# A change to a kernel

A Trainium2 kernel in Tile. Each change is traced through the code before it is run; then its result is given, and at the end why.

## The inputs

From the reference program:

~~~python
kernel_name = 'mk_hybrid_d1_jaxref_r8_52dbc0'
~~~

The reference program's inputs, by name, type and shape:

~~~text
L0_attn_a_x: float32 [4, 1024, 128]
L0_attn_a_Wq: float32 [128, 128]
L0_attn_a_Wk: float32 [128, 128]
L0_attn_a_Wv: float32 [128, 128]
L0_attn_a_Wo: float32 [128, 128]
L0_attn_b_ln_g: float32 [128]
L0_attn_b_ln_b: float32 [128]
L0_attn_b_W_in: float32 [128, 512]
L0_attn_b_conv_w: float32 [256, 4]
L0_attn_b_conv_b: float32 [256]
L0_attn_b_W_xp: float32 [256, 40]
L0_attn_b_W_dt: float32 [8, 256]
L0_attn_b_b_dt: float32 [256]
L0_attn_b_A_log: float32 [256, 16]
L0_attn_b_D_param: float32 [256]
L0_attn_b_W_out: float32 [256, 128]
L0_attn_b_res_scale: float32 [1]
L0_ffn_k0: bool [256, 512]
L0_ffn_k1: bool [512, 512]
L0_ffn_k2: bool [512, 128]
L0_ffn_s0: float32 []
L0_ffn_s1: float32 []
L0_ffn_s2: float32 []
~~~

## The kernel

This version passes the check below. Parts that the changes do not touch are left out, as marked.

~~~python
from contextlib import ExitStack, contextmanager
from itertools import chain
import concourse.bass as bass
import concourse.tile as tile
from concourse import bass_utils, mybir
from concourse._compat import with_exitstack
F32 = mybir.dt.float32
BF16 = mybir.dt.bfloat16
I32 = mybir.dt.int32
U8 = mybir.dt.uint8
F32R = mybir.dt.float32r
AF = mybir.ActivationFunctionType
ALU = mybir.AluOpType
AX = mybir.AxisListType
PSUM = bass.MemoryType.PSUM
P = 128
B, T, C = 4, 1024, 128
NP = B // 2
R = 64
NT = T // R
H, HD = 16, 8
W = 32
# ... lines 23 to 25 left out
FF = 512
E, N, DC, DR = 256, 16, 4, 8
NH = E // P
CH = 512
@with_exitstack
def hybrid_kernel(ctx: ExitStack, tc: tile.TileContext, x, Wq, Wk, Wv, Wo, ln_g, ln_b, W_in, conv_w,
# ... lines 32 to 34 left out
    class InOrder:
        def __init__(self, engine):
            self.engine = engine
# ... lines 38 to 42 left out
    ve, te, sc, gp = (InOrder(e) for e in (nc.vector, nc.tensor, nc.scalar, nc.gpsimd))
    const = ctx.enter_context(tc.tile_pool(name="const", bufs=1))
    xpool = ctx.enter_context(tc.tile_pool(name="xpool", bufs=1))
    small = ctx.enter_context(tc.tile_pool(name="small", bufs=4))
    dram = ctx.enter_context(tc.tile_pool(name="dram", bufs=1, space=bass.MemoryType.DRAM))
    pools = []
    def bank(name):
        return pools[-1].tile([P, CH], F32, tag="ps", name=name)
    @contextmanager
    def banks(n):
        with tc.tile_pool(name=f"psum{len(pools)}", bufs=n, space=PSUM) as pool:
            pools.append(pool)
            yield
            pools.pop()
    xs = []
    for bp in range(NP):
# ... lines 59 to 61 left out
        for bp in range(NP):
# ... lines 63 to 69 left out
    ident = const.tile([P, P], F32, name="ident")
# ... lines 71 to 73 left out
    spread = const.tile([P, N, P], BF16, name="spread")
    def tables():
        with tc.tile_pool(name="setup", bufs=1) as setup:
# ... lines 77 to 104 left out
    def ln_stats(src, name):
        st = small.tile([P, 4, 6], F32, tag="st", name=f"st_{name}")
        mv = small.tile([P, 4, 2], F32, tag="mv", name=f"mv_{name}")
        for i in range(4):
            ve.bn_stats(st[:, i, :], src[:, i, :])
            ve.bn_aggr(mv[:, i, :], st[:, i, :])
        rs = small.tile([P, 4], F32, tag="rs", name=f"rs_{name}")
        gp.tensor_scalar_add(rs, mv[:, :, 1:2].rearrange("p m o -> p (m o)"), EPS)
        gp.tensor_tensor(rs, rs, minus_half, ALU.pow)
        return mv, rs
    def ln_apply(dst, src, stats, name):
        mv, rs = stats
        nm = small.tile([P, 4], F32, tag="nm", name=f"nm_{name}")
        ve.scalar_tensor_tensor(nm, mv[:, :, 0:1].rearrange("p m o -> p (m o)"), -1.0, rs, ALU.mult, ALU.mult)
        for i in range(4):
            sc.activation(dst[:, i, :], src[:, i, :], AF.Identity, bias=nm[:, i : i + 1], scale=rs[:, i : i + 1])
    def attention(actx):
        wp = actx.enter_context(tc.tile_pool(name="attw", bufs=1))
        ap2 = actx.enter_context(tc.tile_pool(name="att2", bufs=2))
# ... lines 124 to 126 left out
        tiles = [(bp, m) for bp in range(NP) for m in range(NT)]
# ... lines 128 to 144 left out
        def weights_in():
            wt = spare("wt")
            for i in range(4):
                te.transpose(wt[:, i * C : (i + 1) * C], wsrc[i], ident)
            sc.copy(wqkv.rearrange("p i c -> p (i c)"), wt[:, : 3 * C])
            sc.copy(woT, wt[:, 3 * C :])
        rs = wp.tile([P, NP, NT], F32, name="rs_a")
        nm = wp.tile([P, NP, NT], F32, name="nm_a")
        def stats(bp, c):
            ms = slice(4 * c, 4 * c + 4)
            st = small.tile([P, 4, 6], F32, tag="sta", name=f"sta{bp}_{c}", bufs=2)
            mv = small.tile([P, 4, 2], F32, tag="mva", name=f"mva{bp}_{c}", bufs=2)
            for i in range(4):
                ve.bn_stats(st[:, i, :], xs[bp][:, 4 * c + i, :])
                ve.bn_aggr(mv[:, i, :], st[:, i, :])
            sd = small.tile([P, 4], F32, tag="sda", name=f"sda{bp}_{c}", bufs=2)
            sc.activation(sd, mv[:, :, 1:2].rearrange("p m o -> p (m o)"), AF.Sqrt, bias=eps_t)
            ve.reciprocal(rs[:, bp, ms], sd)
            ve.scalar_tensor_tensor(
                nm[:, bp, ms], mv[:, :, 0:1].rearrange("p m o -> p (m o)"), -1.0, rs[:, bp, ms], ALU.mult, ALU.mult
            )
        kv = [ap2.tile([P, NT, 2 * C], F32, name=f"kv{bp}", tag="kv") for bp in range(NP)]
        vS = [ap2.tile([P, C, NT], F32, name=f"vS{bp}", tag="vS") for bp in range(NP)]
        prep = {}
        def prep_steps(cc):
            bp, c = divmod(cc, NT // 4)
            xn = ap2.tile([P, 4, C], F32, name=f"xn{cc}", tag="xn")
            for i in range(4):
                m = 4 * c + i
                sc.activation(
                    xn[:, i, :], xs[bp][:, m, :], AF.Identity, bias=nm[:, bp, m : m + 1], scale=rs[:, bp, m : m + 1]
                )
            tp = spare(f"tp{cc}")
            for i in range(4):
                te.transpose(tp[:, i * P : (i + 1) * P], xn[:, i, :], ident)
            yield
            xnT = ap2.tile([P, CH], F32, name=f"xnT{cc}", tag="xnT")
            sc.copy(xnT, tp)
            pq, pk = spare(f"pq{cc}"), spare(f"pk{cc}")
            te.matmul(pq, wqkv[:, 0, :], xnT, start=True, stop=True)
            te.matmul(pk, wqkv[:, 1, :], xnT, start=True, stop=True)
            def project(i):
                pn = spare(f"pn{cc}_{i}")
                te.matmul(
                    pn[:, : 3 * C], xnT[:, i * P : (i + 1) * P], wqkv.rearrange("p i c -> p (i c)"),
# ... lines 190 to 192 left out
            qs = ap2.tile([P, 4, C], F32, name=f"qs{cc}", tag="qs")
            def keep_rows(i, pn):
                m = 4 * c + i
                sc.copy(qs[:, i], pn[:, :C])
                sc.copy(kv[bp][:, m], pn[:, C : 3 * C])
                sc.copy(vS[bp][:, :, m], pn[:, 2 * C : 3 * C])
            yield
            qT = ap3.tile([P, CH], F32, name=f"qT{cc}", tag="qT")
            sc.copy(qT, pq)
            kT = ap2.tile([P, CH], F32, name=f"kT{cc}", tag="kT")
            sc.copy(kT, pk)
            kx = kxs[cc % 2]
            for h in range(H):
                rows = slice(h * HD, (h + 1) * HD)
                nc.sync.dma_start(kx[rows, :, h % HB, :], kT[rows, :].rearrange("p (t x) -> p t x", t=4))
            for i0 in (0, 2):
                pn = project(i0), project(i0 + 1)
                yield
                keep_rows(i0, pn[0])
                keep_rows(i0 + 1, pn[1])
            vd = dram.tile([4, P, C], F32, name=f"vd{cc}")
            nc.sync.dma_start(vd.rearrange("t p c -> p t c"), kv[bp][:, 4 * c : 4 * c + 4, C:])
            vr = ap2.tile([P, 16, C], F32, name=f"vr{cc}", tag="vr")
# ... lines 216 to 220 left out
        S, E, rdens, win, prods, prodv, ew, psum, outs = ({} for _ in range(9))
        def scores(i):
            bp, m = tiles[i]
            qT, kx, _, _ = prep[i // 4]
# ... lines 225 to 227 left out
            for g in range(4):
                rows = slice(g * W, (g + 1) * W)
                for hf in range(2):
                    ch = slice(hf * 64, hf * 64 + 64)
                    heads = slice(hf * HB, (hf + 1) * HB)
                    q = qT[ch, q0 + g * W : q0 + (g + 1) * W]
                    te.matmul(
                        ps[rows, heads, 0, :], q, kx[ch, i % 4, :, g * W : (g + 1) * W], start=True, stop=True
                    )
                    if g % 2:
                        before = kx[ch, i % 4, :, (g - 1) * W : g * W]
                    elif m:
                        before = before_tile[ch, :, (g + 1) * W : (g + 2) * W]
                    else:
                        continue
                    te.matmul(ps[rows, heads, 1, :], q, before, start=True, stop=True)
            S[i] = ap2.tile([P, H, W + NT], F32, name=f"S{i}", tag="S")
            sc.copy(S[i][:, :, :W], ps[:, :, 0, :])
        def product(i):
            bp, m = tiles[i]
            if m:
                prods[i] = ap3.tile([P, NT - 1, C], F32, name=f"prod{i}", tag="prod")
                gp.tensor_tensor(
                    prods[i][:, :m], kv[bp][:, :m, :C],
                    prep[i // 4][2][:, i % 4 : i % 4 + 1, :].to_broadcast([P, m, C]), ALU.mult,
                )
        def softmax_scores(i):
            bp, m = tiles[i]
            n = W + m
            ps, s = psum.pop(("s", i)), S[i]
            if m:
                ve.copy_predicated(
                    s[:, :, :W], prev_mask.unsqueeze(1).to_broadcast([P, H, W]), ps[:, :, 1, :]
                )
                ve.tensor_reduce(
                    s[:, :, W:n].rearrange("p h m -> p m h"),
                    prods.pop(i)[:, :m].rearrange("p m (h d) -> p m h d", h=H), AX.X, ALU.add,
                )
            else:
                for g in range(4):
                    rows = slice(g * W, (g + 1) * W)
                    data = ps[rows, :, 1, :] if g % 2 else neg[rows].unsqueeze(2).to_broadcast([W, H, W])
                    ve.copy_predicated(
                        s[rows, :, :W], prev_mask[rows].unsqueeze(1).to_broadcast([W, H, W]), data
# ... lines 272 to 274 left out
            ve.tensor_tensor(s[:, :, :n], s[:, :, :n], mx.unsqueeze(2).to_broadcast([P, H, n]), ALU.subtract)
        def softmax_exp(i):
            n = W + tiles[i][1]
            E[i] = ap2.tile([P, H, W + NT], F32, name=f"E{i}", tag="E")
            sc.activation(E[i][:, :, :n], S.pop(i)[:, :, :n], AF.Exp, scale=SCALE)
        def softmax_sum(i):
            bp, m = tiles[i]
            n = W + m
            den = small.tile([P, H], F32, name=f"den{i}", tag="den")
            ve.tensor_reduce(den, E[i][:, :, :n], AX.X, ALU.add)
            rdens[i] = small.tile([P, H], F32, name=f"rden{i}", tag="rden")
            ve.reciprocal(rdens[i], den)
        def normalise(i):
            bp, m = tiles[i]
            n = W + m
            rden = rdens.pop(i)
            win[i] = ap2.tile([P, H, W], F32, name=f"ew{i}", tag="ew")
            gp.tensor_tensor(win[i], E[i][:, :, :W], rden.unsqueeze(2).to_broadcast([P, H, W]), ALU.mult)
            if m:
                er = E[i][:, :, W:n]
                gp.tensor_tensor(er, er, rden.unsqueeze(2).to_broadcast([P, H, m]), ALU.mult)
                prodv[i] = ap3.tile([P, C, NT - 1], F32, name=f"prodv{i}", tag="prod")
                gp.tensor_tensor(
                    prodv[i][:, :, :m].rearrange("p (h d) m -> p h d m", h=H),
                    vS[bp][:, :, :m].rearrange("p (h d) m -> p h d m", h=H),
                    er.unsqueeze(2).to_broadcast([P, H, HD, m]), ALU.mult,
                )
            del E[i]
        def weights(i):
            pt = spare(f"pt{i}")
            e = win.pop(i).rearrange("p h k -> p (h k)")
            for j in range(4):
                te.transpose(pt[:, j * P : (j + 1) * P], e[:, j * P : (j + 1) * P], ident)
            pt3 = pt.rearrange("p (a q) -> p a q", q=W)
            eo = ap2.tile([P, 16, W], F32, name=f"eo{i}", tag="eo")
            ve.tensor_tensor(eo, pt3, own_t.unsqueeze(1).to_broadcast([P, 16, W]), ALU.mult)
            ep = ap2.tile([P, 16, W], F32, name=f"ep{i}", tag="ep")
            if long(i):
                ve.tensor_tensor(ep, pt3, prev_t.unsqueeze(1).to_broadcast([P, 16, W]), ALU.mult)
            else:
                sc.copy(ep.rearrange("p a q -> p (a q)"), pt)
            ew[i] = eo, ep
        def long(i):
            return tiles[i][1] >= NT // 2
        def weights_before(i):
            if not long(i):
                eo, ep = ew[i]
                gp.tensor_sub(ep, ep, eo)
        def strided(i):
            bp, m = tiles[i]
            if m:
                outs[i] = ap2.tile([P, C], F32, name=f"or{i}", tag="or")
                ve.tensor_reduce(outs[i], prodv.pop(i)[:, :, :m], AX.X, ALU.add)
        def spread_values(i):
            vr = prep[i // 4][3]
            for a in range(4):
                rows = slice(a * W, (a + 1) * W)
                src = vr[rows, i % 4 * 4 : i % 4 * 4 + 4].rearrange("k g (j a d) -> k (g j) a d", j=4, d=HD)
                dst = vbs[i % 4][rows].rearrange("k g (j a d) -> k (g j) a d", j=4, d=HD)
                sc.copy(dst[:, :, a], src[:, :, a])
        def values(i):
            bp, m = tiles[i]
            eo, ep = (t.rearrange("p (j g) q -> p j g q", g=4) for t in ew.pop(i))
            vb, before = vbs[i % 4], vbs[(i - 1) % 4]
            pa = spare(f"pa{i}").rearrange("p (g j q) -> p g j q", g=4, j=4)
            for g in range(4):
                te.matmul(pa[:, g], vb[:, g], eo[:, :, g], start=g == 0, stop=False, skip_group_check=True)
            for g in range(4):
                if g % 2 or m:
                    te.matmul(
                        pa[:, g], vb[:, g - 1] if g % 2 else before[:, g + 1], ep[:, :, g],
# ... lines 346 to 348 left out
            for j in range(4):
                rows = slice(j * W, (j + 1) * W)
                sc.copy(oT[rows].rearrange("c (g q) -> c g q", g=4), pa[rows, :, j])
            orT = None
            if m:
                pot = spare(f"pot{i}")
                te.transpose(pot[:, :P], outs.pop(i), ident)
                orT = ap2.tile([P, P], F32, name=f"orT{i}", tag="orT")
                sc.copy(orT, pot[:, :P])
            outs[i] = oT, orT
        def project_out(i):
            bp, m = tiles[i]
            oT, orT = outs.pop(i)
            py = outs[i] = spare(f"py{i}")[:, :C]
            te.matmul(py, oT, woT, start=True, stop=orT is None)
            if orT is not None:
                te.matmul(py, orT, woT, start=False, stop=True)
        def residual(i):
            bp, m = tiles[i]
            ve.tensor_add(xs[bp][:, m, :], xs[bp][:, m, :], outs.pop(i))
        LEAD = 6
        preps = {}
        last = len(tiles)
        for i in range(-LEAD, last + 4):
            def at(k, stage):
                if 0 <= i + k < last:
                    stage(i + k)
            cc, step = divmod(i + LEAD, 4)
            if i < 0 and i + LEAD < NT // 4:
                for bp in range(NP):
                    stats(bp, i + LEAD)
# ... lines 380 to 386 left out
            at(-4, residual)
            at(-3, values)
            at(0, softmax_scores)
            at(1, scores)
            if step == 0 and cc < last // 4:
                preps[cc] = prep_steps(cc)
            for k in list(preps):
                next(preps[k], None)
            at(-2, spread_values)
            at(0, softmax_exp)
            at(-2, strided)
            at(-2, weights_before)
    with ExitStack() as actx:
        keep.append(True)
# ... lines 401 to 422 stand in the diff
                if w.may():
                    w.run()
    fw = ctx.enter_context(tc.tile_pool(name="ffnw", bufs=1))
    fx = ctx.enter_context(tc.tile_pool(name="ffnx", bufs=2))
    with tc.tile_pool(name="kload", bufs=1) as kl:
        k0s = kl.tile([P, 2, FF], U8, name="k0s")
        nc.gpsimd.dma_start(k0s, k0.rearrange("(i p) f -> p i f", p=P))
        k1s = kl.tile([P, 4, FF], U8, name="k1s")
        nc.gpsimd.dma_start(k1s, k1.rearrange("(i p) f -> p i f", p=P))
        k2s = kl.tile([P, 4, C], U8, name="k2s")
        nc.gpsimd.dma_start(k2s, k2.rearrange("(i p) f -> p i f", p=P))
        scal = fw.tile([P, 4], F32, name="scal")
        for i, s in enumerate((s0, s1, s2, res_scale)):
            nc.gpsimd.dma_start(scal[:, i : i + 1], s.partition_broadcast(P))
# ... lines 437 to 439 left out
        ve.tensor_single_scalar(below, scal[:, 0:2], 0.0, op=ALU.is_lt)
        ve.tensor_sub(sign, sign, below)
        total = fw.tile([P, 1], F32, name="total")
        ve.tensor_mul(below, scal[:, 0:2], sign)
        ve.tensor_scalar_mul(below, below, 2.0)
        ve.tensor_mul(total, below[:, 0:1], below[:, 1:2])
        ve.tensor_mul(total, total, scal[:, 2:3])
        twice = fw.tile([P, 2], F32, name="twice")
        ve.tensor_scalar_mul(twice, sign, 2.0)
        w0 = fw.tile([P, FF], F32R, name="w0")
        diff = kl.tile([P, FF], F32, name="diff")
        ve.tensor_sub(diff, k0s[:, 0], k0s[:, 1])
        ve.tensor_scalar_mul(w0, diff, twice[:, 0:1])
        w1 = fw.tile([P, 4, FF], F32R, name="w1")
# ... lines 454 to 538 stand in the diff
        return t
    g_t, b_t = vec("ln_g", ln_g, 1), vec("ln_b", ln_b, 1)
    cb_t, bdt_t, dp_t = vec("cb", conv_b, NH), vec("bdt", b_dt, NH), vec("dp", D_param, NH)
    w_in = mw.tile([P, 2 * E], F32, name="w_in")
    nc.sync.dma_start(w_in, W_in)
    cw = mw.tile([P, NH, DC], F32, name="cw")
    nc.gpsimd.dma_start(cw, conv_w.rearrange("(h p) k -> p h k", p=P))
    w_xp = mw.tile([P, NH, 6 * N + DR], F32, name="w_xp")
    xp = W_xp.rearrange("(h p) r -> p h r", p=P)
    for i in range(3):
        nc.gpsimd.dma_start(w_xp[:, :, 2 * N * i : 2 * N * (i + 1)], xp[:, :, DR:])
    nc.gpsimd.dma_start(w_xp[:, :, 6 * N :], xp[:, :, :DR])
    w_dt = mw.tile([6 * N + DR, E], F32, name="w_dt")
    nc.gpsimd.dma_start(w_dt[6 * N :, :], W_dt)
    a_t = mw.tile([P, NH, N], F32, name="a_t")
    nc.gpsimd.dma_start(a_t, A_log.rearrange("(h p) n -> p h n", p=P))
    sc.activation(a_t, a_t, AF.Exp)
    ve.tensor_scalar_mul(a_t, a_t, -1.0)
    w_out = mw.tile([P, NH, C], F32, name="w_out")
    nc.sync.dma_start(w_out, W_out.rearrange("(h p) c -> p h c", p=P))
    conv_d = mw.tile([P, NH, DC, P], F32, name="conv_d")
    skip_d = mw.tile([P, NH, P], F32, name="skip_d")
    for h in range(NH):
# ... lines 562 to 821 stand in the diff
        "L0_attn_b_W_out", "L0_attn_b_res_scale", "L0_ffn_k0", "L0_ffn_k1", "L0_ffn_k2",
        "L0_ffn_s0", "L0_ffn_s1", "L0_ffn_s2"]
def kernel(**inputs):
    import numpy as np
    import concourse.bacc as bacc
    nc = bacc.Bacc("TRN2", target_bir_lowering=False, num_devices=1)
    arrays, args = {}, []
    for name in _INS:
        a = np.ascontiguousarray(inputs[name])
        if a.ndim == 0:
            a = a.reshape(1)
        arrays[f"in_{name}_dram"] = a
        args.append(nc.dram_tensor(f"in_{name}_dram", a.shape, mybir.dt.from_np(a.dtype), kind="ExternalInput").ap())
    args.append(nc.dram_tensor("out_0_dram", (B, T, C), F32, kind="ExternalOutput").ap())
# ... lines 836 to 839 left out
~~~

## The check

Each version is built for the chip and then run in the instruction-level simulator with its race detector on. The run must end, and the outputs must be finite and agree with the reference within bounds. A version can fail by a data race, a semaphore race, a deadlock, NaN or inf, wrong values, a read of memory that it has not written, or a refusal by the build. The simulator fills memory that was never written with NaN and refuses most reads of bytes that still belong to an earlier tile. Tile gives a tile its slot at its first write; tiles of one tag take their slots in the order in which the code first writes them, while other ready work may be reordered; a deadlock over slots is found when the kernel is built. The race detector takes semaphore waits and drains, with what follows from them, as order. Queue order serves between TensorE's matmuls and transposes, except in the row-tile case below; on another engine it does not order a compute instruction's write after an earlier compute instruction's read, whatever the distance. It also counts as data races, when nothing orders them, two engines on one PSUM bank and 32-partition quadrant, reads included; two matmuls from different row tiles of one tiling mode into one bank and quadrant; and two Pool instructions in which different Q7 cores both read or both write the same 16 partitions, the cores being counted from each operand's start partition. A wait on an engine's compute instruction covers its earlier compute instructions. Most reads of SBUF or PSUM bytes last written under another tensor's name are refused, padding included.

## Change 1, to the kernel above

~~~diff
--- before.py
+++ after.py
@@ -401,22 +401,19 @@
         attention(actx)
         keep.clear()
     class Piece:
-        def __init__(self, banks=0, evict=False, same=False, ready=None):
-            self.banks, self.evict, self.same, self.ready = banks, evict, same, ready
-    FILL, FILL2, EVICT, NEXT, SAME = Piece(1), Piece(2), Piece(evict=True), Piece(), Piece(same=True)
+        def __init__(self, banks=0, us=0.0, evict=False, same=False, ready=None):
+            self.banks, self.us, self.evict, self.same, self.ready = banks, us, evict, same, ready
+    EVICT, NEXT, SAME = Piece(evict=True), Piece(), Piece(same=True)
+    def fill(us, banks=1):
+        return Piece(banks, us)
     class Work:
-        def __init__(self, pieces, length, first, last):
-            self.pieces, self.length, self.first, self.last = pieces, length, first, last
-            self.done, self.turn = 0, None
+        def __init__(self, pieces):
+            self.pieces = pieces
             self.next = next(pieces, None)
         def run(self):
-            if not self.next.evict:
-                self.done += 1
             self.next = next(self.pieces, None)
         def may(self):
             return self.next is not None and (self.next.ready is None or self.next.ready())
-        def due(self, i):
-            return self.done < self.length * (i + 1 - self.first) / (self.last + 1 - self.first)
     def weave(*works):
         while any(w.next for w in works):
             for w in works:
@@ -454,85 +451,82 @@
         ve.tensor_scalar(w1, k1s, twice[:, 1:2], sign[:, 1:2], ALU.mult, ALU.subtract)
         w2 = fw.tile([P, 4, C], F32R, name="w2")
         ve.tensor_scalar(w2, k2s, 2.0, -1.0, ALU.mult, ALU.add)
-    fed = {}
-    MLP_PIECES = (NT // 4) * 10
-    NORM_PIECES = (NT // 4) * 5
-    PRE_PIECES = 2 * 16
-    OUT_PIECES = NT // 4
-    def mlp(bp, tag, store, hp=None):
+    fed = set()
+    CT = NT // 4
+    HALF = CT // 2
+    def mlp(bp, c, tag, split, pool, store=False):
         xt = xs[bp]
-        parts = 1 if hp is None else 2
-        kind = F32 if hp is None else F32R
+        parts = 2 if split else 1
+        kind = F32R if split else F32
         def wt(w):
-            return w.bitcast(F32) if hp is None else w
+            return w if split else w.bitcast(F32)
         def evict(dst, src, relu):
             if relu:
                 sc.activation(dst[:, 0], src, AF.Relu)
             else:
                 sc.copy(dst[:, 0], src)
-            if hp is not None:
+            if split:
                 high = dst[:, 0].bitcast(F32)
                 if relu:
                     ve.scalar_tensor_tensor(dst[:, 1], src, 0.0, high, ALU.max, ALU.subtract)
                 else:
                     ve.tensor_sub(dst[:, 1], src, high)
-        for c in range(NT // 4):
-            u = f"{tag}{bp}_{c}"
-            tiles = xt[:, 4 * c : 4 * c + 4, :]
-            yield NEXT
-            stats = ln_stats(tiles, f"f{u}")
-            yield NEXT
-            xn = fx.tile([P, 4, C], F32, name=f"fxn{u}", tag="fxn")
-            ln_apply(xn, tiles, stats, f"f{u}")
-            yield FILL
-            tp = bank(f"ftp{u}")
+        u = f"{tag}{bp}_{c}"
+        tiles = xt[:, 4 * c : 4 * c + 4, :]
+        yield NEXT
+        stats = ln_stats(tiles, f"f{u}")
+        yield NEXT
+        xn = fx.tile([P, 4, C], F32, name=f"fxn{u}", tag="fxn")
+        ln_apply(xn, tiles, stats, f"f{u}")
+        yield fill(1.2)
+        tp = bank(f"ftp{u}")
+        for i in range(4):
+            te.transpose(tp[:, i * P : (i + 1) * P], xn[:, i, :], ident)
+        yield EVICT
+        xnT = pool.tile([P, 2, CH], kind, name=f"fxnT{u}", tag="fxnT")
+        evict(xnT, tp, False)
+        h1 = pool.tile([P, 4, 2, CH], kind, name=f"h1{u}", tag="h1")
+        h2 = pool.tile([P, 4, CH], F32, name=f"h2{u}", tag="h2")
+        for f0 in (0, 2):
+            yield fill(1.0 if split else 1.8, 2)
+            pf = [bank(f"pf{u}_{f0 + f}") for f in range(2)]
+            for f in range(2):
+                w = wt(w0[:, (f0 + f) * P : (f0 + f + 1) * P])
+                for s in range(parts):
+                    te.matmul(pf[f], w, xnT[:, s], start=s == 0, stop=s == parts - 1)
+            yield EVICT
+            for f in range(2):
+                evict(h1[:, f0 + f], pf[f], True)
+        for f in range(4):
+            yield fill(2.0 if split else 3.5)
+            pg = bank(f"pg{u}_{f}")
             for i in range(4):
-                te.transpose(tp[:, i * P : (i + 1) * P], xn[:, i, :], ident)
+                w = wt(w1[:, i, f * P : (f + 1) * P])
+                for s in range(parts):
+                    te.matmul(pg, w, h1[:, i, s], start=i + s == 0, stop=i == 3 and s == parts - 1)
             yield EVICT
-            xnT = (hp or f2).tile([P, parts, CH], kind, name=f"fxnT{u}", tag="fxnT")
-            evict(xnT, tp, False)
-            h1 = (hp or f1).tile([P, 4, parts, CH], kind, name=f"h1{u}", tag="h1")
-            h2 = (hp or f1).tile([P, 4, parts, CH], kind, name=f"h2{u}", tag="h2")
-            for f0 in (0, 2):
-                yield FILL2
-                pf = [bank(f"pf{u}_{f0 + f}") for f in range(2)]
-                for f in range(2):
-                    w = wt(w0[:, (f0 + f) * P : (f0 + f + 1) * P])
-                    for s in range(parts):
-                        te.matmul(pf[f], w, xnT[:, s], start=s == 0, stop=s == parts - 1)
-                yield EVICT
-                for f in range(2):
-                    evict(h1[:, f0 + f], pf[f], True)
+            sc.activation(h2[:, f], pg, AF.Relu)
+        yield fill(3.9)
+        po = bank(f"pfo{u}")
+        for i in range(4):
             for f in range(4):
-                yield FILL
-                pg = bank(f"pg{u}_{f}")
-                for i in range(4):
-                    w = wt(w1[:, i, f * P : (f + 1) * P])
-                    for s in range(parts):
-                        te.matmul(pg, w, h1[:, i, s], start=i + s == 0, stop=i == 3 and s == parts - 1)
-                yield EVICT
-                evict(h2[:, f], pg, True)
-            yield FILL
-            po = bank(f"pfo{u}")
-            for i in range(4):
-                for f in range(4):
-                    for s in range(parts):
-                        te.matmul(
-                            po[:, i * C : (i + 1) * C], h2[:, f, s, i * P : (i + 1) * P], wt(w2[:, f]),
-                            start=f + s == 0, stop=f == 3 and s == parts - 1,
-                        )
-            yield EVICT
-            xc = tiles.rearrange("p m c -> p (m c)")
-            ve.scalar_tensor_tensor(xc, po, total, xc, ALU.mult, ALU.add)
-            if store:
-                for b2 in range(2):
-                    nc.sync.dma_start(
-                        out[2 * bp + b2].rearrange("(m r) c -> r m c", r=R)[:, 4 * c : 4 * c + 4, :],
-                        xt[b2 * R : (b2 + 1) * R, 4 * c : 4 * c + 4, :],
-                    )
-            fed[tag, bp] = c + 1
+                te.matmul(
+                    po[:, i * C : (i + 1) * C], h2[:, f, i * P : (i + 1) * P], w2[:, f].bitcast(F32),
+                    start=f == 0, stop=f == 3,
+                )
+        yield EVICT
+        xc = tiles.rearrange("p m c -> p (m c)")
+        ve.scalar_tensor_tensor(xc, po, total, xc, ALU.mult, ALU.add)
+        if store:
+            for b2 in range(2):
+                nc.sync.dma_start(
+                    out[2 * bp + b2].rearrange("(m r) c -> r m c", r=R)[:, 4 * c : 4 * c + 4, :],
+                    xt[b2 * R : (b2 + 1) * R, 4 * c : 4 * c + 4, :],
+                )
+        fed.add((tag, bp, c))
     mw = ctx.enter_context(tc.tile_pool(name="mamw", bufs=1))
-    mn = ctx.enter_context(tc.tile_pool(name="mamn", bufs=1))
+    mn = ctx.enter_context(tc.tile_pool(name="mamn", bufs=2))
+    f1 = ctx.enter_context(tc.tile_pool(name="ffn1", bufs=1))
     def vec(name, src, n):
         t = mw.tile([P, n], F32, name=name)
         nc.gpsimd.dma_start(t, src.rearrange("(h p) -> p h", p=P))
@@ -562,260 +556,297 @@
         for k in range(DC):
             gp.tensor_scalar_mul(conv_d[:, h, k], ident, cw[:, h, k : k + 1])
         gp.tensor_scalar_mul(skip_d[:, h], ident, dp_t[:, h : h + 1])
-    def mamba_norm(bp):
-        xnT = mn.tile([P, 2, T], F32, name=f"mxnT{bp}", tag="mxnT")
-        mamba_in[bp] = xnT
-        for c in range(NT // 4):
-            u = f"{bp}_{c}"
-            tiles = xs[bp][:, 4 * c : 4 * c + 4, :]
-            yield Piece(ready=lambda c=c: fed.get(("a", bp), 0) > c)
-            stats = ln_stats(tiles, f"z{u}")
+    tails = [mw.tile([P, NH, DC - 1], F32, name=f"tail{b2}") for b2 in range(2)]
+    carry = [mw.tile([P, NH, N], F32, name=f"carry{b2}") for b2 in range(2)]
+    parts_in_order = [(b, f) for bp in range(NP) for f in range(2) for b in (2 * bp, 2 * bp + 1)]
+    order_of = {k: i for i, k in enumerate(parts_in_order)}
+    PAIRS = N // 2
+    units = [(b, f, h, j) for b, f in parts_in_order for h in range(NH) for j in range(PAIRS)]
+    PER = NH * PAIRS
+    mamba_in, mamba_pre, prepared = {}, {}, set()
+    now = [0]
+    def mamba_norm(bp, c):
+        u = f"{bp}_{c}"
+        f = c // HALF
+        tiles = xs[bp][:, 4 * c : 4 * c + 4, :]
+        before = order_of[2 * bp, f] - 4
+        yield Piece(
+            ready=lambda: ("a", bp, c) in fed and (before < 0 or parts_in_order[before + 1] in prepared)
+        )
+        stats = ln_stats(tiles, f"z{u}")
+        yield NEXT
+        z = fx.tile([P, 4, C], F32, name=f"z{u}", tag="z")
+        ln_apply(z, tiles, stats, f"z{u}")
+        gp.tensor_add(tiles, tiles, z)
+        yield NEXT
+        stats = ln_stats(z, f"n{u}")
+        yield NEXT
+        xn = fx.tile([P, 4, C], F32, name=f"mxn{u}", tag="fxn")
+        ln_apply(xn, z, stats, f"n{u}")
+        if c % HALF == 0:
+            mamba_in[bp, f] = mn.tile([P, 2, CH], F32, name=f"mxnT{bp}_{f}", tag="mxnT")
+        yield fill(1.2)
+        tp = bank(f"mtp{u}")
+        for i in range(4):
+            te.transpose(tp[:, i * P : (i + 1) * P], xn[:, i, :], ident)
+        yield EVICT
+        t0 = c % HALF * 4 * R
+        ve.tensor_scalar(
+            mamba_in[bp, f][:, :, t0 : t0 + 4 * R].rearrange("p b (m r) -> p m b r", r=R),
+            tp.rearrange("p (m b r) -> p m b r", b=2, r=R), g_t, b_t, ALU.mult, ALU.add,
+        )
+        fed.add(("n", bp, c))
+    def mamba_pre_half(b, f):
+        bp, b2, k = b // 2, b % 2, order_of[b, f]
+        yield Piece(
+            ready=lambda: all(("n", bp, c) in fed for c in range(f * HALF, (f + 1) * HALF))
+            and (k < 2 or now[0] >= (k - 1) * PER + 3)
+            and (k < 3 or ("o", *parts_in_order[k - 3]) in fed),
+            same=True,
+        )
+        v = f"{b}_{f}"
+        xnT = mamba_in[bp, f][:, b2, :]
+        u = m1.tile([P, NH, CH + DC - 1], F32, name=f"u{v}", tag="zu")
+        gate = m2.tile([P, NH, CH], F32, name=f"gate{v}", tag="gate", bufs=3)
+        u2 = m2.tile([P, NH, CH], F32, name=f"u2{v}", tag="u2")
+        dt = m2.tile([P, NH, CH], F32, name=f"dt{v}", tag="dt")
+        du = m2.tile([P, NH, CH], F32, name=f"du{v}", tag="du")
+        bc = m2.tile([6 * N, CH], BF16, name=f"bc{v}", tag="bc")
+        bd = dram.tile([N, CH], F32, name=f"bd{v}")
+        dtl = m1.tile([6 * N + DR, CH], F32, name=f"dtl{v}", tag="dtl")
+        mamba_pre[b, f] = gate, u2, dt, du, bc, bd
+        if f:
+            gp.tensor_copy(u[:, :, : DC - 1], tails[b2])
+        else:
+            gp.memset(u[:, :, : DC - 1], 0.0)
+        yield fill(1.8, 2)
+        pu = [bank(f"pu{v}_{h}") for h in range(NH)]
+        for h in range(NH):
+            te.matmul(pu[h], w_in[:, h * P : (h + 1) * P], xnT, start=True, stop=True)
+        yield EVICT
+        for h in range(NH):
+            sc.copy(u[:, h, DC - 1 :], pu[h])
+        if f == 0:
+            gp.tensor_copy(tails[b2], u[:, :, CH:])
+        yield fill(1.8, 2)
+        pz = [bank(f"pz{v}_{h}") for h in range(NH)]
+        for h in range(NH):
+            te.matmul(pz[h], w_in[:, E + h * P : E + (h + 1) * P], xnT, start=True, stop=True)
+        yield EVICT
+        for h in range(NH):
+            sc.activation(gate[:, h], pz[h], AF.Silu)
+        for h in range(NH):
+            yield fill(3.5)
+            pc = bank(f"pc{v}_{h}")
+            for k in range(DC):
+                te.matmul(pc, conv_d[:, h, k], u[:, h, k : k + CH], start=k == 0, stop=k == DC - 1)
+            yield EVICT
+            sc.activation(u2[:, h], pc, AF.Silu, bias=cb_t[:, h : h + 1])
+        yield fill(1.8)
+        px = bank(f"px{v}")
+        for h in range(NH):
+            te.matmul(px[: 6 * N + DR], w_xp[:, h], u2[:, h], start=h == 0, stop=h == NH - 1)
+        yield EVICT
+        sc.copy(bc, px[: 6 * N])
+        sc.copy(dtl[6 * N :], px[6 * N : 6 * N + DR])
+        sc.copy(dtl[:N], px[:N])
+        nc.sync.dma_start(bd, dtl[:N])
+        res = m1.tile([P, CH], F32, name=f"res{v}", tag="res")
+        ve.tensor_sub(res[: 4 * N], px[: 4 * N], bc[: 4 * N])
+        yield SAME
+        ve.tensor_copy(bc[: 4 * N], res[: 4 * N])
+        ve.tensor_sub(res[: 2 * N], res[: 2 * N], bc[: 2 * N])
+        ve.tensor_copy(bc[: 2 * N], res[: 2 * N])
+        yield fill(1.8, 2)
+        pd = [bank(f"pd{v}_{h}") for h in range(NH)]
+        for h in range(NH):
+            te.matmul(pd[h], w_dt[6 * N :, h * P : (h + 1) * P], dtl[6 * N :], start=True, stop=True)
+        yield EVICT
+        e = m1.tile([P, NH, CH], F32, name=f"e{v}", tag="e")
+        for h in range(NH):
+            sc.activation(e[:, h], pd[h], AF.Abs, bias=bdt_t[:, h : h + 1])
+            ve.tensor_scalar(dt[:, h], pd[h], bdt_t[:, h : h + 1], 0.0, ALU.add, ALU.max)
+        sc.activation(e, e, AF.Exp, scale=-1.0)
+        yield NEXT
+        w = m1.tile([P, NH, CH], F32, name=f"w{v}", tag="w")
+        ve.tensor_scalar_add(w, e, 1.0)
+        flat = [t.rearrange("p h t -> p (h t)") for t in (e, w)]
+        ve.scalar_tensor_tensor(flat[0], flat[1], 1.0, flat[0], ALU.subtract, ALU.subtract)
+        yield NEXT
+        sc.activation(w, w, AF.Ln)
+        for h in range(NH):
             yield NEXT
-            z = fx.tile([P, 4, C], F32, name=f"z{u}", tag="z")
-            ln_apply(z, tiles, stats, f"z{u}")
-            gp.tensor_add(tiles, tiles, z)
+            gp.tensor_sub(w[:, h], w[:, h], e[:, h])
+            gp.tensor_add(dt[:, h], dt[:, h], w[:, h])
             yield NEXT
-            stats = ln_stats(z, f"n{u}")
-            yield NEXT
-            xn = fx.tile([P, 4, C], F32, name=f"mxn{u}", tag="fxn")
-            ln_apply(xn, z, stats, f"n{u}")
-            yield FILL
-            tp = bank(f"mtp{u}")
+            gp.tensor_mul(du[:, h], dt[:, h], u2[:, h])
+        prepared.add((b, f))
+    def mamba_out(b, f):
+        yield Piece(ready=lambda: ("g", b, f) in fed, same=True)
+        xt, gate = xs[b // 2], mamba_pre[b, f][0]
+        rows = slice((b % 2) * R, (b % 2 + 1) * R)
+        for q in range(HALF):
+            yield fill(2.2)
+            po = bank(f"pmo{b}_{f}{q}")
             for i in range(4):
-                te.transpose(tp[:, i * P : (i + 1) * P], xn[:, i, :], ident)
-            yield EVICT
-            ve.tensor_scalar(
-                xnT[:, :, c * 4 * R : (c + 1) * 4 * R].rearrange("p b (m r) -> p m b r", r=R),
-                tp.rearrange("p (m b r) -> p m b r", b=2, r=R), g_t, b_t, ALU.mult, ALU.add,
-            )
-            fed["n", bp] = c + 1
-    chunks = [slice(c * CH, (c + 1) * CH) for c in range(T // CH)]
-    mamba_in, mamba_pre, prepared = {}, {}, set()
-    def mamba_pre_batch(b):
-        yield Piece(ready=lambda: fed.get(("n", b // 2), 0) >= NT // 8, same=True)
-        xnT = mamba_in[b // 2][:, b % 2, :]
-        u = m1.tile([P, NH, T + DC - 1], F32, name=f"u{b}", tag="zu")
-        gate = m2.tile([P, NH, T], F32, name=f"gate{b}", tag="gate")
-        u2 = [m2.tile([P, T], F32, name=f"u2{b}_{h}", tag="u2", bufs=3) for h in range(NH)]
-        dt = m2.tile([P, NH, T], F32, name=f"dt{b}", tag="dt")
-        du = m2.tile([P, NH, T], F32, name=f"du{b}", tag="du")
-        bc = m2.tile([6 * N, T], BF16, name=f"bc{b}", tag="bc")
-        bd = dram.tile([N, T], F32, name=f"bd{b}")
-        dtl = m1.tile([6 * N + DR, T], F32, name=f"dtl{b}", tag="dtl")
-        mamba_pre[b] = gate, u2, dt, du, bc, bd
-        gp.memset(u[:, :, : DC - 1], 0.0)
-        for c, cols in enumerate(chunks):
-            yield Piece(2, ready=lambda c=c: fed.get(("n", b // 2), 0) >= (c + 1) * NT // 8)
-            pu = [bank(f"pu{b}_{h}{c}") for h in range(NH)]
-            for h in range(NH):
-                te.matmul(pu[h], w_in[:, h * P : (h + 1) * P], xnT[:, cols], start=True, stop=True)
-            yield EVICT
-            for h in range(NH):
-                sc.copy(u[:, h, DC - 1 + c * CH : DC - 1 + (c + 1) * CH], pu[h])
-            yield FILL2
-            pz = [bank(f"pz{b}_{h}{c}") for h in range(NH)]
-            for h in range(NH):
-                te.matmul(pz[h], w_in[:, E + h * P : E + (h + 1) * P], xnT[:, cols], start=True, stop=True)
-            yield EVICT
-            for h in range(NH):
-                sc.activation(gate[:, h, cols], pz[h], AF.Silu)
-            for h in range(NH):
-                yield FILL
-                pc = bank(f"pc{b}_{h}{c}")
-                for k in range(DC):
-                    te.matmul(
-                        pc, conv_d[:, h, k], u[:, h, k + c * CH : k + (c + 1) * CH], start=k == 0, stop=k == DC - 1
-                    )
-                yield EVICT
-                sc.activation(u2[h][:, cols], pc, AF.Silu, bias=cb_t[:, h : h + 1])
-            yield FILL
-            px = bank(f"px{b}_{c}")
-            for h in range(NH):
-                te.matmul(px[: 6 * N + DR], w_xp[:, h], u2[h][:, cols], start=h == 0, stop=h == NH - 1)
-            yield EVICT
-            sc.copy(bc[:, cols], px[: 6 * N])
-            sc.copy(dtl[6 * N :, cols], px[6 * N : 6 * N + DR])
-            sc.copy(dtl[:N, cols], px[:N])
-            nc.sync.dma_start(bd[:, cols], dtl[:N, cols])
-            res = m1.tile([P, CH], F32, name=f"res{b}_{c}", tag="res")
-            ve.tensor_sub(res[: 4 * N], px[: 4 * N], bc[: 4 * N, cols])
-            yield SAME
-            ve.tensor_copy(bc[: 4 * N, cols], res[: 4 * N])
-            ve.tensor_sub(res[: 2 * N], res[: 2 * N], bc[: 2 * N, cols])
-            ve.tensor_copy(bc[: 2 * N, cols], res[: 2 * N])
-            yield FILL2
-            pd = [bank(f"pd{b}_{h}{c}") for h in range(NH)]
-            for h in range(NH):
-                te.matmul(
-                    pd[h], w_dt[6 * N :, h * P : (h + 1) * P], dtl[6 * N :, cols], start=True, stop=True
-                )
-            yield EVICT
-            e = m1.tile([P, NH, CH], F32, name=f"e{b}_{c}", tag="e")
-            for h in range(NH):
-                sc.activation(e[:, h], pd[h], AF.Abs, bias=bdt_t[:, h : h + 1])
-                ve.tensor_scalar(dt[:, h, cols], pd[h], bdt_t[:, h : h + 1], 0.0, ALU.add, ALU.max)
-            sc.activation(e, e, AF.Exp, scale=-1.0)
-            yield NEXT
-            w = m1.tile([P, NH, CH], F32, name=f"w{b}_{c}", tag="w")
-            ve.tensor_scalar_add(w, e, 1.0)
-            flat = [t.rearrange("p h t -> p (h t)") for t in (e, w)]
-            ve.scalar_tensor_tensor(flat[0], flat[1], 1.0, flat[0], ALU.subtract, ALU.subtract)
-            yield NEXT
-            sc.activation(w, w, AF.Ln)
-            for h in range(NH):
-                yield NEXT
-                gp.tensor_sub(w[:, h], w[:, h], e[:, h])
-                gp.tensor_add(dt[:, h, cols], dt[:, h, cols], w[:, h])
-                yield NEXT
-                gp.tensor_mul(du[:, h, cols], dt[:, h, cols], u2[h][:, cols])
-        prepared.add(b)
-    def mamba_out(b):
-        xt, gate = xs[b // 2], mamba_pre[b][0]
-        rows = slice((b % 2) * R, (b % 2 + 1) * R)
-        for q in range(NT // 4):
-            yield FILL
-            po = bank(f"pmo{b}_{q}")
-            for i in range(4):
-                m = 4 * q + i
+                t0 = (4 * q + i) * R
                 for h in range(NH):
                     te.matmul(
-                        po[rows, i * C : (i + 1) * C], gate[:, h, m * R : (m + 1) * R], w_out[:, h],
+                        po[rows, i * C : (i + 1) * C], gate[:, h, t0 : t0 + R], w_out[:, h],
                         start=h == 0, stop=h == NH - 1,
                     )
             yield EVICT
-            xc = xt[rows, 4 * q : 4 * q + 4, :].rearrange("p m c -> p (m c)")
+            c = f * HALF + q
+            xc = xt[rows, 4 * c : 4 * c + 4, :].rearrange("p m c -> p (m c)")
             ve.scalar_tensor_tensor(xc, po[rows, :], scal[rows, 3:4], xc, ALU.mult, ALU.add)
-            fed["o", b] = q + 1
-    states = [(b, h, n) for b in range(B) for h in range(NH) for n in range(N)]
-    PER = NH * N
+        fed.add(("o", b, f))
     def scans(wide, other, ready):
         bss, dbs, das, hss, pcs = {}, {}, {}, {}, {}
         py = {}
+        last = len(units) - 1
         def load_b(i):
-            if i < len(states):
-                b, _, n = states[i]
-                ready(b)
-                bss[i] = m2.tile([P, T], F32, name=f"bs{i}", tag="bs", bufs=3)
-                nc.sync.dma_start(bss[i], mamba_pre[b][5][n, :].partition_broadcast(P))
+            if i <= last:
+                b, f, _, j = units[i]
+                ready(b, f)
+                bss[i] = m2.tile([P, 2, CH], F32, name=f"bs{i}", tag="bs", bufs=3)
+                nc.sync.dma_start(bss[i], mamba_pre[b, f][5][2 * j : 2 * j + 2, :].partition_broadcast(P))
         def drive(i):
-            if i < len(states):
-                b, h, n = states[i]
-                dbs[i] = m2.tile([P, T], F32, name=f"db{i}", tag="db", bufs=3)
-                gp.tensor_tensor(dbs[i], mamba_pre[b][3][:, h], bss.pop(i), ALU.mult)
-        def decay(i):
-            if i < len(states):
-                b, h, n = states[i]
-                das[i] = wide.tile([P, T], F32, name=f"da{i}", tag="da")
-                sc.activation(das[i], mamba_pre[b][2][:, h], AF.Exp, scale=a_t[:, h, n : n + 1])
-        def pair(i):
-            if 0 <= i < len(states):
-                gp.tensor_add(hss[i + 1], hss[i + 1], hss.pop(i))
+            if i <= last:
+                b, f, h, _ = units[i]
+                dbs[i] = m2.tile([P, 2, CH], F32, name=f"db{i}", tag="db", bufs=3)
+                gp.tensor_tensor(
+                    dbs[i], mamba_pre[b, f][3][:, h].unsqueeze(1).to_broadcast([P, 2, CH]), bss.pop(i), ALU.mult
+                )
+        def decay(i, k):
+            if i <= last:
+                b, f, h, j = units[i]
+                n = 2 * j + k
+                das[i, k] = wide.tile([P, CH], F32, name=f"da{i}_{k}", tag="da", bufs=2)
+                sc.activation(das[i, k], mamba_pre[b, f][2][:, h], AF.Exp, scale=a_t[:, h, n : n + 1])
+        def fold(i):
+            if 0 <= i <= last:
+                gp.tensor_add(hss[i][:, 0], hss[i][:, 0], hss[i][:, 1])
         def total(i):
-            if i < 0:
+            if not 0 <= i <= last:
                 return
-            b, h, n = states[i]
-            if n == 1:
-                py[b, h] = wide.tile([P, T], F32, name=f"pys{b}_{h}", tag="pys")
-                for cols in chunks:
-                    te.matmul(py[b, h][:, cols], skip_d[:, h], mamba_pre[b][1][h][:, cols], start=True, stop=False)
-            hs = hss.pop(i)
-            for cols in chunks:
-                te.matmul(py[b, h][:, cols], ident, hs[:, cols], start=False, stop=n == N - 1)
+            b, f, h, j = units[i]
+            if j == 0:
+                py[b, f, h] = wide.tile([P, CH], F32, name=f"pys{b}_{f}{h}", tag="pys")
+                te.matmul(py[b, f, h], skip_d[:, h], mamba_pre[b, f][1][:, h], start=True, stop=False)
+            te.matmul(py[b, f, h], ident, hss.pop(i)[:, 0], start=False, stop=j == PAIRS - 1)
         def gated(i):
-            if i >= 0 and states[i][2] == N - 1:
-                b, h, _ = states[i]
-                gate = mamba_pre[b][0]
-                ve.tensor_mul(gate[:, h], gate[:, h], py.pop((b, h)))
+            if not 0 <= i <= last:
+                return
+            b, f, h, j = units[i]
+            if j == PAIRS - 1:
+                gate = mamba_pre[b, f][0]
+                ve.tensor_mul(gate[:, h], gate[:, h], py.pop((b, f, h)))
+                if h == NH - 1:
+                    fed.add(("g", b, f))
         for i in range(3):
             load_b(i)
         for i in range(2):
             drive(i)
-        decay(0)
-        for i, (b, h, n) in enumerate(states):
+        for k in range(2):
+            decay(0, k)
+        for i, (b, f, h, j) in enumerate(units):
+            now[0] = i
             load_b(i + 3)
             drive(i + 2)
-            if n % 2 == 0:
-                pair(i - 2)
-            hss[i] = m2.tile([P, T], F32, name=f"hs{i}", tag="hs", bufs=4)
-            ve.tensor_tensor_scan(hss[i], das.pop(i), dbs.pop(i), 0.0, ALU.mult, ALU.add)
-            pc = wide.tile([P, T], F32, name=f"pcc{i}", tag="pcc")
-            for cols in chunks:
-                te.matmul(pc[:, cols], spread[: 6 * N, n, :], mamba_pre[b][4][:, cols], start=True, stop=True)
-            if n % 2:
-                total(i - 2)
-            other(i, False)
-            decay(i + 1)
-            ve.tensor_tensor(hss[i], hss[i], pc, ALU.mult)
-            gated(i - 2)
-            other(i, True)
-        pair(len(states) - 2)
-        total(len(states) - 1)
-        gated(len(states) - 1)
+            fold(i - 1)
+            hs = hss[i] = m2.tile([P, 2, CH], F32, name=f"hs{i}", tag="hs", bufs=4)
+            db = dbs.pop(i)
+            for k in range(2):
+                n = 2 * j + k
+                first = carry[b % 2][:, h, n : n + 1] if f else 0.0
+                ve.tensor_tensor_scan(hs[:, k], das.pop((i, k)), db[:, k], first, ALU.mult, ALU.add)
+            if f == 0:
+                ve.tensor_copy(carry[b % 2][:, h, 2 * j : 2 * j + 2].unsqueeze(2), hs[:, :, CH - 1 :])
+            pc = wide.tile([P, 2, CH], F32, name=f"pcc{i}", tag="pcc")
+            for k in range(2):
+                te.matmul(
+                    pc[:, k], spread[: 6 * N, 2 * j + k, :], mamba_pre[b, f][4], start=True, stop=True
+                )
+            evictions()
+            for k in range(2):
+                decay(i + 1, k)
+            pieces(0.5)
+            ve.tensor_tensor(hs, hs, pc, ALU.mult)
+            gated(i - 3)
+            total(i - 2)
+            evictions()
+            pieces(0.5)
+        fold(last)
+        for i in (last - 1, last):
+            gated(i - 1)
+            total(i)
+        gated(last)
+    SPARE = 3
+    RATE = 3.0
     works = []
+    owed = [0.0]
     def evictions():
         for w in works:
             while w.next is not None and w.next.evict:
                 w.run()
-    def pieces(i, paced=True):
-        banks_left = 2
+    def pieces(share, forced=False):
+        owed[0] = min(owed[0] + share * RATE, RATE)
+        left = SPARE
         for w in works:
             moved = False
-            while w.may() and not w.next.evict and w.next.banks <= banks_left and not (paced and not w.due(i)):
-                if moved and not w.next.same:
+            while w.may() and not w.next.evict and w.next.banks <= left:
+                if (moved and not w.next.same) or (w.next.us and owed[0] <= 0 and not forced):
                     break
-                banks_left -= w.next.banks
+                left -= w.next.banks
+                owed[0] -= w.next.us
                 w.run()
                 moved = True
-        works[:] = [w for w in works if w.next is not None]
-    def ready(b):
-        while b not in prepared:
+    def ready(b, f):
+        while (b, f) not in prepared:
             evictions()
-            pieces(0, paced=False)
-    def other(i, late):
-        if not late:
-            evictions()
-            return
-        b, h, n = states[i]
-        if h == 0 and n == 1 and b:
-            works.insert(0, Work(mamba_out(b - 1), OUT_PIECES, i, i + 3))
-            if b == 2:
-                works.extend([
-                    Work(mamba_pre_batch(3), PRE_PIECES, i, 3 * PER - 6),
-                    Work(late_mlp(), MLP_PIECES, i + 4, 4 * PER - 2),
-                ])
-        pieces(i)
-    def late_mlp():
-        yield Piece(ready=lambda: fed.get(("o", 1), 0) == NT // 4, same=True)
-        yield from mlp(0, "b", True)
-    with banks(8), tc.tile_pool(name="half", bufs=2) as hp:
-        first = Work(mlp(0, "a", False, hp), 0, 0, 0)
-        norm = Work(mamba_norm(0), 0, 0, 0)
-        weave(first, norm)
-    work = ExitStack()
-    m1 = work.enter_context(tc.tile_pool(name="mam1", bufs=1))
-    m2 = work.enter_context(tc.tile_pool(name="mam2", bufs=2))
-    f1 = work.enter_context(tc.tile_pool(name="ffn1", bufs=1))
-    f2 = work.enter_context(tc.tile_pool(name="ffn2", bufs=2))
+            pieces(0.0, forced=True)
+    def stream(*kinds):
+        for k in kinds:
+            yield from k
+    def late(bp, c, split):
+        f = c // HALF
+        yield Piece(ready=lambda: all(("o", b, f) in fed for b in (2 * bp, 2 * bp + 1)), same=True)
+        yield from mlp(bp, c, "b", split, f1, bp == 1)
+    m1 = ctx.enter_context(tc.tile_pool(name="mam1", bufs=1))
+    m2 = ctx.enter_context(tc.tile_pool(name="mam2", bufs=2))
+    first_half = range(HALF)
+    second_half = range(HALF, CT)
     with banks(8):
-        weave(Work(mamba_pre_batch(0), 0, 0, 0))
-    with banks(2), tc.tile_pool(name="wide", bufs=1, space=PSUM) as wide:
+        weave(
+            Work(stream(*(mlp(0, c, "a", True, f1) for c in first_half))),
+            Work(stream(*(mamba_norm(0, c) for c in first_half))),
+            Work(mamba_pre_half(*parts_in_order[0])),
+        )
+    with banks(SPARE), tc.tile_pool(name="wide", bufs=1, space=PSUM) as wide:
         keep.append(True)
         works.extend([
-            Work(mamba_pre_batch(1), PRE_PIECES, 0, PER - 6),
-            Work(mlp(1, "a", False), MLP_PIECES, 0, PER + 12),
-            Work(mamba_norm(1), NORM_PIECES, -1, 0),
-            Work(mamba_pre_batch(2), PRE_PIECES, PER - 2, 2 * PER - 5),
+            Work(stream(*(mamba_pre_half(*k) for k in parts_in_order[1:]))),
+            Work(stream(*(mamba_norm(0, c) for c in second_half), *(mamba_norm(1, c) for c in range(CT)))),
+            Work(stream(*(mamba_out(*k) for k in parts_in_order[:-1]))),
+            Work(stream(
+                *(mlp(0, c, "a", True, f1) for c in second_half),
+                *(mlp(1, c, "a", False, f1) for c in first_half),
+                *(late(0, c, False) for c in first_half),
+                *(mlp(1, c, "a", False, f1) for c in second_half),
+                *(late(0, c, False) for c in second_half),
+                *(late(1, c, True) for c in first_half),
+            )),
         ])
-        scans(wide, other, ready)
-        while works:
+        scans(wide, None, ready)
+        while any(w.next for w in works):
             evictions()
-            pieces(0, paced=False)
+            pieces(0.0, forced=True)
         keep.clear()
     with banks(8):
-        weave(Work(mamba_out(B - 1), 0, 0, 0))
-    work.close()
-    with banks(8), tc.tile_pool(name="half", bufs=2) as hp:
-        weave(Work(mlp(1, "b", True, hp), 0, 0, 0))
+        weave(
+            Work(mamba_out(*parts_in_order[-1])),
+            *(Work(late(1, c, True)) for c in second_half),
+        )
 _INS = ["L0_attn_a_x", "L0_attn_a_Wq", "L0_attn_a_Wk", "L0_attn_a_Wv", "L0_attn_a_Wo",
         "L0_attn_b_ln_g", "L0_attn_b_ln_b", "L0_attn_b_W_in", "L0_attn_b_conv_w", "L0_attn_b_conv_b",
         "L0_attn_b_W_xp", "L0_attn_b_W_dt", "L0_attn_b_b_dt", "L0_attn_b_A_log", "L0_attn_b_D_param",
~~~

### Trace

1. Inventory, in diff order.
 - Piece/Work: the pacing fields go and `us` arrives; `fill` replaces FILL and FILL2. `weave` is untouched.
 - `mlp`: becomes per chunk. Its tiles `fxnT`, `h1`, `h2` come from `pool`, with `[P, 2, CH]`, `[P, 4, 2, CH]`, `[P, 4, CH]`. `fed` becomes a set.
 - Pools: `mamn` bufs=2; `ffn1` is opened early with bufs=1.
 - Mamba: half sequences of CH=512, new `tails` and `carry`, `gate` bufs=3, `u2/dt/du/bc` bufs=2.
 - `scans`: units of two states; PSUM tags `da` bufs=2, `pys`, `pcc`.
 - Driver: SPARE=3 banks, RATE budget, one stream per kind, and a last `weave` of `mamba_out` and two `late` works.

2. Numbers. NT=16, so CT=4 and HALF=2. One half is 2 chunks × 4 × 64 = 512 = CH columns. PAIRS=8, PER=16, and there are 8 parts: (0,0),(1,0),(0,1),(1,1),(2,0),(3,0),(2,1),(3,1), giving 128 units.

3. PSUM sum during the scans. `da` takes 2 × 2 KiB, `pys` 2 KiB, and `pcc` `[P, 2, CH]` 4 KiB: 5 banks. With `banks(SPARE)` that is 8 of 8. Each `pc[:, k]` matmul stays in one bank.

4. Is `pys`, with one slot, rewritten before its reader is emitted? At the trip where unit i-2 has j==0, `gated(i - 3)` comes first and pops the old accumulator; `total(i - 2)` then writes the new one. The tail after the loop does gated(last-2), total(last-1), gated(last-1), total(last), gated(last). Every accumulator is read once, after its `stop=j == PAIRS - 1`.

5. State across halves. For f==0, `carry[...]` is copied from `hs[:, :, CH - 1 :]` before `ve.tensor_tensor(hs, hs, pc, ALU.mult)` destroys the state; shapes are [P,2,1] both sides. Batch 0 writes in part 0, reads in part 2; batch 2 overwrites in part 4. The reads use `first` only when f is 1, so no byte is read before it is written. `tails` works alike: `u[:, :, CH:]` is the last 3 of 515 columns, written at f==0 and read by `gp.tensor_copy(u[:, :, : DC - 1], tails[b2])`.

6. Could part k's `u2`, `dt`, `du` or `bc` (two slots) be written in the code before part k-2's last read? Part k-2 ends at unit (k-1)·16-1. The `bc` read happens at that trip, and `gated` three trips later, at (k-1)·16+2. The guard `now[0] >= (k - 1) * PER + 3` is one later. `gate` has three slots and waits on `("o", *parts_in_order[k - 3]) in fed`, set after that part's `mamba_out` matmuls are emitted. Both guards cover their readers.

7. Could `ready(b, f)` loop without end while the program is traced? Part k is asked for at trip 16k-3, past the `now` guard. The `o` of part k-3 needs `g`, set by trip 16(k-2)+2. Part 6 needs `mlp(1, 2..3, "a")`, behind `late(0, c)` for the first half, which needs outputs of parts 0 and 1, whose `g` come by trip 34. The norm of (1,0) waits on `parts_in_order[1]` prepared, which frees the oldest of two `mxnT` slots. All conditions can come true.

8. Spare banks: `pieces` spends at most `left = SPARE`, and `evictions()` stands before every later `pieces`, inside `ready` too. The SAME piece in the pre part reads only `res` and `bc`, not `px`. Three slots suffice here.

9. One-slot tags in `ffn1`. Inside the scan phase, and in the first weave, all `mlp` chunks are in one `stream`, so chunk c+1 writes `fxnT` only after chunk c's matmuls stand in the code. The last weave differs:
`*(Work(late(1, c, True)) for c in second_half)` makes two works, A (c=2) and B (c=3), on the same `f1`, bufs=1. The removed code used `half` with bufs=2 and one `mlp` per weave.

10. Run that weave by hand. Both wait for `("o",2,1)` and `("o",3,1)`. `mamba_out(3,1)` stands first in the works and adds the last of these; A and B then start in the same round and take one piece each per round, with equal piece counts. So they move in lock step:
 - round r: A writes `fxnT` A (`evict(xnT, tp, False)`), then B writes `fxnT` B;
 - r+1: A's two `pf` banks for f0=0 and their matmuls, then B's two `pf` banks, whose matmuls read `fxnT` B;
 - r+2: A evicts into `h1` A, B into `h1` B;
 - r+3: A's `pf` banks for f0=2, whose matmuls are the last readers of `fxnT` A.

11. Can the scheduler simply run A ahead of B? `keep.clear()` was called before; what InOrder does with it is in left-out lines, so queue order is not assumed. The slots decide. `fxnT` has one slot: B's first write needs A's tile released, hence A's f0=2 matmuls. These first-write `pf` banks of tag `ps`, and tiles of one tag are first written in code order; B's f0=0 banks stand before them in the code. B's f0=0 matmuls read `fxnT` B. The cycle: `fxnT` B → release of `fxnT` A → A's f0=2 bank write → B's f0=0 bank write → `fxnT` B. Having 8 banks does not open it, since the order of first writes, not the bank count, is the obstacle.

12. Does anything serialise A and B? `late`'s only gate is the two `o` entries, equal for both, and `mlp` yields plain pieces with no `ready`. Nothing holds B back until A ends. `h1`, also of one slot, has the same shape of conflict.

13. Rest. `fxn` has two slots and at most two works use it, so it holds. The SBUF pools shrink: `m2` is about 78 KiB against 104 before, against 28 KiB for `ffn1`, so space is not a likely refusal. `tensor_tensor_scan` takes one PSUM stream and one SBUF stream; its scalar `carry` is [P,1], a legal form by the Trainium skill's VectorE page on scalar operands.

14. Weighing: the scan restructuring holds in every place traced. The slot cycle in the last weave does not depend on timing and is expected to be met when the build allocates slots. The forecast is a deadlock.

Verdict before the run: it deadlocks (chance of passing: 6 in 100).

### Result

The version deadlocked.

~~~text
DeadlockException: Deadlock detected!
Tile fxnTb1_3_7978 (needed by I-7979, InstTensorCopy from kernel.py::40) is waiting for a slot of tag 'fxnT' of pool 'ffn1' (bufs=1); all of that tag's slots are held by fxnTb1_2_7973.
If the tiles on a line above must be live at the same time, raise bufs= for their tag or give some of them another tag.
  line 867, in kernel: with tile.TileContext(nc) as tc:
~~~

## Trying a fix

Steps 9 to 12 found this. `fxnTb1_2` is work A's tile and `fxnTb1_3` work B's; I-7979, the waiting `InstTensorCopy`, is B's `evict(xnT, tp, False)`. The one slot of `fxnT` in `ffn1` stays with A, whose last readers need `ps` banks queued behind B's.

~~~diff
--- before.py
+++ after.py
@@ -846,5 +846,5 @@
         weave(
             Work(mamba_out(*parts_in_order[-1])),
-            *(Work(late(1, c, True)) for c in second_half),
+            Work(stream(*(late(1, c, True) for c in second_half))),
         )
 _INS = ["L0_attn_a_x", "L0_attn_a_Wq", "L0_attn_a_Wk", "L0_attn_a_Wv", "L0_attn_a_Wo",
~~~

One stream puts all matmuls of chunk 2 in the code before chunk 3 writes `fxnT`, `h1` or `h2`, so one slot of each suffices, as in the scan phase. `mamba_out` uses none of these tags, its gate is already met, and SBUF space is unchanged. No slot cycle remains in the traced code. The remaining risk is a race or a wrong value in the restructured scans, which the failed build kept from being simulated. Chance of passing: 77 in 100.

The patched version produced NaN or inf.

~~~text
output 0 (4, 1024, 128): relative error nan (under 2e-2 is asked for); farthest at (0, 0, 0): nan for -10.068406105041504; 262144 of 524288 elements are not finite
~~~

### A second try, on top of the first

The run shows the first fault is gone: the build found no deadlock, and a second fault that it hid now shows. Batches 0 and 1 make up 2 × 1024 × 128 = 262144 elements, exactly the count that is not finite, and the farthest element (0, 0, 0) is in batch 0. Pair bp=0 holds those batches. Output is stored in `mlp` only under `if store:`. The change's `late` passes `bp == 1` there, so `late(0, c, False)` updates `xs[0]` for all four chunks and sends none of it to `out`; no other printed line does. Its bytes stay as the simulator fills them, NaN. The removed code passed True for pair 0 in `late_mlp` and True for pair 1. A repair has to store every final chunk, and `late` is the one caller with tag "b".

~~~diff
--- before.py
+++ after.py
@@ -812,5 +812,5 @@
         f = c // HALF
         yield Piece(ready=lambda: all(("o", b, f) in fed for b in (2 * bp, 2 * bp + 1)), same=True)
-        yield from mlp(bp, c, "b", split, f1, bp == 1)
+        yield from mlp(bp, c, "b", split, f1, True)
     m1 = ctx.enter_context(tc.tile_pool(name="mam1", bufs=1))
     m2 = ctx.enter_context(tc.tile_pool(name="mam2", bufs=2))
~~~

Every pair and chunk passes through `late` once, so its two stores per chunk cover all four batches. Pair 0 gains 4 × 2 = 8 DMAs that only read `xs[0]` after its last update, take no tile slot and write disjoint parts of `out`. Pair 1 already comes out finite through the same scans and stores. What remains is a wrong finite value or a race that the message did not reach, for pair 0 above all. Chance of passing: 92 in 100.

The patched version passed the check.

The pass confirms both repairs: one stream removes the slot cycle, and the flag gives batches 0 and 1 their stores. It settles nothing about the chip. The last patch cures its fault and adds no order. The first try's line gives up the weaving of chunks 2 and 3 that the change had added at the end. Its forecast placed the remaining risk "in the restructured scans", but the second fault lay in the store flag. The NaN message gives only a count and one place, so its tie to all of pair 0 was inferred, and the passing run bears it out. No left-out line was guessed at.

## Why change 1 failed

Two rules decide the case. By the check's description, tiles of one tag are first written in code order. Works that alternate on a one-slot tag can therefore deadlock when the release of the first tile needs a `ps` bank placed behind one that waits for the second tile. The message names the waiting tile and its holder, not this path through the banks. Before the change no `weave` held more than one `mlp` work, and that work drew on `half` with bufs=2.

The second fault: an output slice that no DMA writes keeps its NaN fill, as the check's description has it of memory never written. `late` passed `bp == 1` as `store`, so pair 0 was computed and never stored. Before the change, `mlp(0, "b", True)` in `late_mlp` stored it.

On a chip. The build stops while the instructions are being ordered, so no program exists and nothing reaches a chip.

The trace in hindsight. Steps 9 to 11 decided the deadlock; the message confirms the tag, the pool and both tiles, though not the bank link. Step 12's added conflict over `h1` is cured by the same single stream.

Step 13 is too broad in "The SBUF pools shrink": `ffn1` grew from 16 KiB (`h1` and `h2` of 8 each) to 28, though `m1`, `m2`, `ffn1` and the removed `ffn2` together fell from about 146 KiB to 122. Its sums of 78 and 104 KiB for `m2` are right.

The trace missed the second fault, the store flag in `late`.

To carry over. When one loop over chunks is split into several works that are woven together, count for each pool tag how many works hold a tile at once against its bufs. Follow the store flag through every call as well, so that each output slice still has a writer.
